# A change to a kernel

A Trainium2 kernel in raw Bass. Each change is traced through the code before it is run; then its result is given, and at the end why.

## The inputs

From the reference program:

~~~python
kernel_name = 'mk_cond_seq_d1_seqx_r2_d9a2a7'
_drawn_inputs = setup_inputs
def setup_inputs(seed: int=0):
    np.random.seed(seed)
    _w = jnp.asarray
    def _rec_inputs():
        import jax
        import jax.numpy as jnp
        _rk = jax.random.key(seed)
        x = -0.000125 + 0.9999 * jax.random.normal(jax.random.fold_in(_rk, 1), (4, 1024, 512), jnp.float32)
        _lenS = 1024 - jax.random.randint(jax.random.fold_in(_rk, 7), (4,), 0, max(1, 1024 // 4) + 1, jnp.int32)
        _lenS2 = 1024 - jax.random.randint(jax.random.fold_in(_rk, 8), (4,), 0, max(1, 1024 // 4) + 1, jnp.int32)
        cond_256 = 0.0061147 + 1.02565 * jax.random.normal(jax.random.fold_in(_rk, 11), (4, 128), jnp.float32)
        return (x, cond_256)
    x, cond_256 = _rec_inputs()
    def _L0_cond_setup():
        import jax, jax.numpy as jnp
        import numpy as np
        DIM = 512
        BN = 128
        H = 128
        DELTA_SCALE = 0.1
        key = jax.random.key(seed)
        ks = jax.random.split(key, 10)
        B, L = (16, 1024)
        def init(k, shape, fan_in):
            bound = 1.0 / np.sqrt(fan_in)
            return jax.random.uniform(k, shape, jnp.float32, -bound, bound)
        return {'x': jax.random.normal(ks[0], (B, L, DIM), jnp.float32), 'h_lang': jax.random.normal(ks[1], (B, H), jnp.float32), 'Wd': init(ks[2], (BN, DIM), DIM), 'bd': init(ks[3], (BN,), DIM), 'Wu': init(ks[4], (DIM, BN), BN), 'bu': init(ks[5], (DIM,), BN), 'Wdd': init(ks[6], (BN * DIM, H), H), 'bdd': init(ks[7], (BN * DIM,), H), 'Wdu': init(ks[8], (DIM * BN, H), H), 'bdu': init(ks[9], (DIM * BN,), H)}
    _L0_cond_all = _L0_cond_setup()
    _L0_cond_in = {k: v for k, v in _L0_cond_all.items() if k in ('Wd', 'bd', 'Wu', 'bu', 'Wdd', 'bdd', 'Wdu', 'bdu')}
    del _L0_cond_all
    return {'x': x, 'cond_256': cond_256, 'L0_cond_Wd': _L0_cond_in['Wd'], 'L0_cond_bd': _L0_cond_in['bd'], 'L0_cond_Wu': _L0_cond_in['Wu'], 'L0_cond_bu': _L0_cond_in['bu'], 'L0_cond_Wdd': _L0_cond_in['Wdd'], 'L0_cond_bdd': _L0_cond_in['bdd'], 'L0_cond_Wdu': _L0_cond_in['Wdu'], 'L0_cond_bdu': _L0_cond_in['bdu']}
def setup_inputs(seed=0):
    import zlib
    import numpy as np
    out = dict(_drawn_inputs(seed))
    spreads = {}
    factors = {'L0_cond_bd': 4.991}
    for name, (base, spread) in spreads.items():
        noise = np.random.default_rng([zlib.crc32(name.encode()), seed]).standard_normal(out[name].shape)
        drawn = base * np.exp(spread * noise) if base else spread * noise
        out[name] = jnp.asarray(drawn.astype(out[name].dtype))
    for name, factor in factors.items():
        out[name] = (out[name] * factor).astype(out[name].dtype)
    return out
~~~

## The kernel

This version passes the check below.

~~~python
from contextlib import ExitStack
import concourse.bass as bass
from concourse import mybir
P = 128
QUAD = 32
B, L, D, N, H = 4, 1024, 512, 128, 128
DELTA_SCALE = 0.1
K = 16
CHUNK_ROWS = P * K
R = H // QUAD
Q = P // QUAD
COLS = K * QUAD
SLOTS = 4
CHUNKS = D * N // CHUNK_ROWS
GROUPS = CHUNKS // SLOTS
GROUP_CHUNKS_LOOPED = 2 * SLOTS
TURNS = CHUNKS // GROUP_CHUNKS_LOOPED
SQ = SLOTS * Q
PART = SQ * B
FILL = SLOTS * P + SQ * B
FILL_STEP = P + Q * B
W_RING = 4
C = D // P
I = L // P
UNIT_I = 2
DOWN_UNITS = B * I // UNIT_I
BATCH_UNITS = I // UNIT_I
BANK_C = 2
BANK_RING = 4
X_BANKS = DOWN_UNITS * C // BANK_C
HALF = D // 2
UP_I = 2
UP_UNITS = B * I // UP_I
X_LAG = 2
XT_RING = 3
DOWN_AT = {j + 3: j for j in range(DOWN_UNITS)}
UP_START = 19
UP_AT_A = {}
UP_AT_B = {}
_v = 0
for _t in range(UP_START, CHUNKS):
    if _t % 4 == 2 and _v < UP_UNITS:
        UP_AT_A[_t] = _v
        _v += 1
    if _v < UP_UNITS:
        UP_AT_B[_t] = _v
        _v += 1
assert _v == UP_UNITS
UP_LAG = 2
BU_AT = 3
BU_DVE_UNITS = UP_UNITS // 2
BU_DVE_AT = CHUNKS - BU_DVE_UNITS // 2
X_PIECES = 2 * B
X_LOAD_AT = {0: 0, **{2 * h + 1: h for h in range(1, X_PIECES)}}
BOTH_FROM = 2
ONE_FROM = 20
def later(count, back):
    return not isinstance(count, int) or count >= back
def hyper_adapter(nc, x, cond, Wd, bd, Wu, bu, Wdd, bdd, Wdu, bdu, out):
    fp32, fp32r = mybir.dt.float32, mybir.dt.float32r
    ALU = mybir.AluOpType
    ACT = mybir.ActivationFunctionType
    wdd_chunks = Wdd.rearrange("(c p k) h -> c p (k h)", p=P, k=K)
    wdu_chunks = Wdu.rearrange("(c p k) h -> c p (k h)", p=P, k=K)
    x_rows = x.rearrange("b (p i) d -> b p i d", p=P)
    out_rows = out.rearrange("b (p i) d -> b p i d", p=P)
    ctx = ExitStack()
    with ctx:
        def sb(name, shape, dt=fp32):
            return ctx.enter_context(nc.sbuf_tensor(name, shape, dt))
        def pb(name, shape, dt=fp32):
            return ctx.enter_context(nc.psum_tensor(name, shape, dt))
        def sem(name):
            return ctx.enter_context(nc.semaphore(name))
        xs = sb("xs", [P, B, I, D])
        w = sb("w", [P, W_RING, K * H])
        tA = sb("tA", [P, 2, 2, COLS])
        tB = sb("tB", [P, 2, 2, COLS])
        hiA = sb("hiA", [P, 2, 2, COLS], fp32r)
        loA = sb("loA", [P, 2, 2, COLS], fp32r)
        hiB = sb("hiB", [P, 2, 2, COLS], fp32r)
        loB = sb("loB", [P, 2, 2, COLS], fp32r)
        g_rows = sb("g_rows", [P, 2, COLS])
        wd_b = sb("wd_b", [P, C, B, N])
        wu_b = sb("wu_b", [P, B, D])
        down = sb("down", [P, B, I, P])
        xt = sb("xt", [P, XT_RING, C, UNIT_I * P])
        base_u = sb("base_u", [P, D])
        st_split = sb("st_split", [P, R, FILL], fp32r)
        ident = sb("ident", [P, P])
        bu_all = sb("bu_all", [P, D])
        bd_col = sb("bd_col", [P, 1])
        h32 = sb("h32", [P, R, B])
        h_hi = sb("h_hi", [P, R, B], fp32r)
        h_lo = sb("h_lo", [P, R, B], fp32r)
        cond_rows = xt[0:B, 0, 0, 0:H].rearrange("b (r i) -> b r i", i=QUAD)
        cond_rep = xt[0:B, 0, 1:3, :].rearrange("b c (r q i) -> b (c r) q i", q=Q, i=QUAD)
        st_full = xs[:, B - 1, 0:3, :].rearrange("p i d -> p (i d)")[:, 0:2 * FILL].rearrange(
            "p (r z) -> p r z", z=FILL)
        base_d = xs[:, B - 1, 3, :].rearrange("p (c n) -> p c n", c=C)
        st_full2 = wd_b[:].rearrange("p c b n -> p (c b n)")[:, 0:FILL].rearrange(
            "p (r z) -> p r z", z=FILL)
        nat = [down[:, b, 0:C, :] for b in range(B)]
        wd_nat, bdd_nat, wu_nat, bdu_nat = nat
        acc = [pb(f"acc{n}", [P, COLS]) for n in range(2)]
        gt = pb("gt", [P, C, P])
        dn = pb("dn", [P, UNIT_I * P])
        bank = [pb(f"bank{n}", [P, UP_I * HALF]) for n in range(BANK_RING)]
        cond_loaded = sem("cond_loaded")
        base_d_loaded = sem("base_d_loaded")
        base_u_loaded = sem("base_u_loaded")
        w_loaded = [sem(f"w_loaded{n}") for n in range(W_RING)]
        x_loaded = [sem(f"x_loaded{h}") for h in range(X_PIECES)]
        ident_zeroed = sem("ident_zeroed")
        ident_ready = sem("ident_ready")
        stationaries_zeroed = sem("stationaries_zeroed")
        cond_spread = sem("cond_spread")
        cond_turned = sem("cond_turned")
        h_copied = sem("h_copied")
        full_ready = sem("full_ready")
        split_ready = sem("split_ready")
        base_summed = sem("base_summed")
        base_turned = sem("base_turned")
        base_ready = sem("base_ready")
        tA_ready = sem("tA_ready")
        tB_ready = sem("tB_ready")
        hiA_ready = sem("hiA_ready")
        hiB_ready = sem("hiB_ready")
        loA_ready = sem("loA_ready")
        loB_ready = sem("loB_ready")
        sumA_done = sem("sumA_done")
        sumB_done = sem("sumB_done")
        g_ready = sem("g_ready")
        g_turned = sem("g_turned")
        part1_added = sem("part1_added")
        group_added = sem("group_added")
        x_turned = sem("x_turned")
        x_copied = sem("x_copied")
        down_summed = sem("down_summed")
        down_ready = sem("down_ready")
        bu_added = sem("bu_added")
        bu_added_late = sem("bu_added_late")
        up_summed = sem("up_summed")
        unit_final = sem("unit_final")
        out_stored = sem("out_stored")
        block = ctx.enter_context(nc.Block())
        def place(st, part, q):
            v = st[QUAD * q:QUAD * (q + 1)].rearrange("p r (s z) -> p r s z", z=FILL_STEP)
            return v[:, :, :, part * PART + q * B:part * PART + (q + 1) * B]
        def unit_x(v):
            half, b, i0 = v // UP_UNITS, v % UP_UNITS // (I // UP_I), v % (I // UP_I) * UP_I
            return xs[:, b, i0:i0 + UP_I, half * HALF:(half + 1) * HALF]
        def unit_bu(v):
            half = v // UP_UNITS
            bu_half = bu_all[:, half * HALF:(half + 1) * HALF]
            return bu_half.unsqueeze(1).to_broadcast([P, UP_I, HALF])
        def spread(h, q, quarters):
            rows = h[QUAD * q:QUAD * (q + 1), 0:quarters]
            return rows.unsqueeze(2).to_broadcast([QUAD, quarters, SLOTS, B])
        @block.sync
        def _(sp):
            def load_chunk(c, chunk, slot):
                if later(c, W_RING):
                    sp.wait_ge(tA_ready, c - W_RING + 1)
                sp.dma_start(w[:, slot, :], chunk).then_inc(w_loaded[slot], 16)
            def load_x(h):
                i = slice(h % 2 * I // 2, (h % 2 + 1) * I // 2)
                sp.dma_start(xs[:, h // 2, i], x_rows[h // 2, :, i]).then_inc(x_loaded[h], 16)
            def turn(it):
                for u in range(GROUP_CHUNKS_LOOPED):
                    c = GROUP_CHUNKS_LOOPED * it + u
                    load_chunk(c, wdd_chunks[c], u % W_RING)
                    if u == 1 and isinstance(it, int):
                        load_base_d()
            def load_base_d():
                sp.dma_start(wd_nat, Wd.rearrange("n (c d) -> n c d", c=C)).then_inc(base_d_loaded, 16)
                sp.dma_start(bdd_nat, bdd.rearrange("(n c d) -> n c d", c=C, d=P)).then_inc(base_d_loaded, 16)
            def load_base_u():
                sp.dma_start(wu_nat, Wu.rearrange("(c d) n -> d c n", c=C)).then_inc(base_u_loaded, 16)
                sp.dma_start(bdu_nat, bdu.rearrange("(c d n) -> d c n", c=C, n=N)).then_inc(base_u_loaded, 16)
                sp.dma_start(bu_all[:], bu.rearrange("(o d) -> o d", o=1).to_broadcast([P, D])
                             ).then_inc(base_u_loaded, 16)
                sp.dma_start(bd_col[:], bd.rearrange("(p o) -> p o", o=1)).then_inc(base_u_loaded, 16)
            sp.dma_start(cond_rows, cond.rearrange("b (r i) -> b r i", i=QUAD)).then_inc(cond_loaded, 16)
            turn(0)
            with sp.Fori(1, TURNS) as it:
                turn(it)
            def store(v, units):
                half, b, i0 = v // UP_UNITS, v % UP_UNITS // (I // UP_I), v % (I // UP_I) * UP_I
                i0 -= (units - 1) * UP_I
                sp.wait_ge(unit_final, v + 1)
                sp.dma_start(out_rows[b, :, i0:i0 + units * UP_I, half * HALF:(half + 1) * HALF],
                             xs[:, b, i0:i0 + units * UP_I, half * HALF:(half + 1) * HALF]
                             ).then_inc(out_stored, 16)
            stores = 0
            at = {t: v for d in (UP_AT_A, UP_AT_B) for t, v in d.items() if v % 4 == 3}
            for t in range(CHUNKS):
                if t in X_LOAD_AT:
                    load_x(X_LOAD_AT[t])
                if t == 1:
                    load_base_u()
                load_chunk(CHUNKS + t, wdu_chunks[t], t % W_RING)
                if t - UP_LAG - W_RING - 1 in at:
                    store(at.pop(t - UP_LAG - W_RING - 1), 4)
                    stores += 1
            for t in sorted(at):
                store(at[t], 4)
                stores += 1
            for v in range(UP_UNITS + 1, 2 * UP_UNITS, 2):
                store(v, 2)
                stores += 1
            sp.wait_ge(out_stored, 16 * stores)
        @block.vector
        def _(dve):
            dve.wait_ge(cond_loaded, 16)
            nc.vector.tensor_copy(cond_rep, cond_rows.unsqueeze(2).to_broadcast([B, R, Q, QUAD])
                                  ).then_inc(cond_spread, 1)
            dve.wait_ge(cond_turned, 1)
            nc.vector.tensor_copy(h32[:], gt[:, 0, 0:R * B].rearrange("p (r b) -> p r b", b=B)
                                  ).then_inc(h_copied, 1)
            dve.wait_ge(h_copied, 1)
            nc.vector.tensor_copy(h_hi[:], h32[:]).then_inc(h_copied, 1)
            dve.wait_ge(h_copied, 2)
            nc.vector.tensor_tensor(h_lo[:], h32[:], h_hi[:].bitcast(fp32), ALU.subtract
                                    ).then_inc(h_copied, 1)
            dve.wait_ge(h_copied, 3)
            dve.wait_ge(stationaries_zeroed, 1)
            for q in range(Q):
                nc.vector.tensor_copy(place(st_full, 0, q), spread(h32, q, 2)).then_inc(full_ready, 1)
            def quarters(slot, r):
                chunk = w[:, slot, :].rearrange("p (k r h) -> p k r h", r=R, h=QUAD)
                return chunk[:, :, r:r + 2, :]
            def transpose_b(c, slot, loaded):
                dve.wait_ge(w_loaded[slot], loaded)
                if later(c, 2):
                    dve.wait_ge(loB_ready, c - 1)
                nc.vector.transpose(tB[:, slot % 2].rearrange("p r (k j) -> p k r j", j=QUAD),
                                    quarters(slot, 2)).then_inc(tB_ready, 1)
            def transpose_a(c, slot):
                if later(c, 2):
                    dve.wait_ge(sumA_done, c - 1)
                nc.vector.transpose(tA[:, slot % 2].rearrange("p r (k j) -> p k r j", j=QUAD),
                                    quarters(slot, 0)).then_inc(tA_ready, 1)
            def add_group(g, parts, base, total):
                dve.wait_ge(g_turned, g + 1)
                nc.vector.tensor_tensor(total, parts[1], base, ALU.add).then_inc(part1_added, 1)
                dve.wait_ge(part1_added, g + 1)
                nc.vector.tensor_tensor(total, parts[0], total, ALU.add).then_inc(group_added, 1)
            def turned_parts():
                v = gt[:].rearrange("p c (a s b) -> p c a s b", s=SQ, b=B)
                return [v[:, :, a] for a in range(2)]
            def add_down_group(g):
                n = bass.ds(g * SQ, SQ)
                total = wd_b[:, :, :, n].rearrange("p c b s -> p c s b")
                base = base_d[:, :, n].unsqueeze(3).to_broadcast([P, C, SQ, B])
                add_group(g, turned_parts(), base, total)
            def add_up_group(g):
                d = slice((g - GROUPS) * D // GROUPS, (g - GROUPS + 1) * D // GROUPS)
                total = wu_b[:, :, d].rearrange("p b (s c) -> p c s b", c=C)
                base = base_u[:, d].rearrange("p (s c) -> p c s", c=C)
                add_group(g, turned_parts(), base.unsqueeze(3).to_broadcast([P, C, SQ, B]), total)
            def turn(it):
                for u in range(GROUP_CHUNKS_LOOPED):
                    c = GROUP_CHUNKS_LOOPED * it + u
                    transpose_b(c, u % W_RING, 16 * (2 * it + u // W_RING + 1))
                    transpose_a(c, u % W_RING)
                    if u == 3 and isinstance(it, int):
                        dve.wait_ge(base_d_loaded, 16 * 2)
                        nc.vector.scalar_tensor_tensor(wd_nat, bdd_nat, DELTA_SCALE, wd_nat,
                                                       ALU.mult, ALU.add).then_inc(base_summed, 1)
                    if u == 3 and not isinstance(it, int):
                        add_down_group(2 * it - 1)
                    if u == SLOTS + 3:
                        if isinstance(it, int):
                            dve.wait_ge(base_ready, 1)
                        add_down_group(2 * it)
            turn(0)
            with dve.Fori(1, TURNS) as it:
                turn(it)
            def add_bu_late(n):
                dve.wait_ge(x_turned, X_BANKS)
                nc.vector.tensor_tensor(unit_x(UP_UNITS + n), unit_x(UP_UNITS + n),
                                        unit_bu(UP_UNITS + n), ALU.add).then_inc(bu_added_late, 1)
            def finish_unit(v):
                place = unit_x(v)
                if UP_UNITS <= v < UP_UNITS + BU_DVE_UNITS:
                    dve.wait_ge(bu_added_late, v - UP_UNITS + 1)
                else:
                    dve.wait_ge(bu_added, v + 1 if v < UP_UNITS else v + 1 - BU_DVE_UNITS)
                dve.wait_ge(up_summed, v + 1)
                nc.vector.tensor_tensor(place, bank[v % BANK_RING][:].rearrange("p (i d) -> p i d", d=HALF),
                                        place, ALU.add).then_inc(unit_final, 1)
            for t in range(CHUNKS):
                c = CHUNKS + t
                transpose_b(c, t % W_RING, 16 * (c // W_RING + 1))
                if BOTH_FROM < t <= ONE_FROM:
                    n = (t - 1) % 2
                    dve.wait_ge(hiA_ready, t - BOTH_FROM)
                    nc.vector.tensor_tensor(loA[:, n], tA[:, n], hiA[:, n].bitcast(fp32),
                                            ALU.subtract).then_inc(loA_ready, 1)
                transpose_a(c, t % W_RING)
                if t == 2:
                    dve.wait_ge(base_u_loaded, 16 * 4)
                    nc.vector.scalar_tensor_tensor(wu_nat, bdu_nat, DELTA_SCALE, wu_nat,
                                                   ALU.mult, ALU.add).then_inc(base_summed, 1)
                if t >= BU_DVE_AT:
                    add_bu_late(t - BU_DVE_AT)
                if t == 2 * SLOTS - 1:
                    dve.wait_ge(base_ready, 2)
                if t % SLOTS == 3:
                    g = c // SLOTS - 1
                    add_down_group(g) if g < GROUPS else add_up_group(g)
                for at in (UP_AT_A, UP_AT_B):
                    if t - UP_LAG in at:
                        finish_unit(at[t - UP_LAG])
            for n in range(CHUNKS - BU_DVE_AT, BU_DVE_UNITS):
                add_bu_late(n)
            for t in range(CHUNKS, CHUNKS + UP_LAG):
                if t == CHUNKS + UP_LAG - 1:
                    add_up_group(2 * GROUPS - 1)
                for at in (UP_AT_A, UP_AT_B):
                    if t - UP_LAG in at:
                        finish_unit(at[t - UP_LAG])
            for v in range(UP_UNITS, 2 * UP_UNITS):
                finish_unit(v)
        @block.scalar
        def _(act):
            act.wait_ge(stationaries_zeroed, 2)
            act.wait_ge(h_copied, 3)
            for q in range(Q):
                nc.scalar.activation(place(st_split, 0, q), spread(h_hi, q, R), ACT.Copy
                                     ).then_inc(split_ready, 1)
                nc.scalar.activation(place(st_split, 1, q), spread(h_lo, q, R), ACT.Copy
                                     ).then_inc(split_ready, 1)
            def round_b(c, slot):
                act.wait_ge(tB_ready, c + 1)
                if later(c, 2):
                    act.wait_ge(sumB_done, c - 1)
                nc.scalar.activation(hiB[:, slot % 2], tB[:, slot % 2], ACT.Copy).then_inc(hiB_ready, 1)
            def copy_group(g, n):
                act.wait_ge(sumA_done, SLOTS * (g + 1))
                act.wait_ge(sumB_done, SLOTS * (g + 1))
                if later(g, 2):
                    act.wait_ge(g_turned, g - 1)
                nc.scalar.activation(g_rows[:, n].rearrange("p (j k) -> p j k", k=K),
                                     acc[n][:].rearrange("p (k j) -> p j k", k=K),
                                     ACT.Copy, scale=DELTA_SCALE).then_inc(g_ready, 1)
            def turn(it):
                for u in range(GROUP_CHUNKS_LOOPED):
                    round_b(GROUP_CHUNKS_LOOPED * it + u, u)
                    if u == 1 and not isinstance(it, int):
                        copy_group(2 * it - 1, 1)
                    if u == 5 and isinstance(it, int):
                        act.wait_ge(base_turned, 1)
                        nc.scalar.activation(base_d[:], bank[0][:].rearrange("p (c n) -> p c n", c=C),
                                             ACT.Copy).then_inc(base_ready, 1)
                    if u == SLOTS + 1:
                        copy_group(2 * it, 0)
            turn(0)
            with act.Fori(1, TURNS) as it:
                turn(it)
            def copy_x(m):
                j, c0 = m // 2, m % 2 * BANK_C
                act.wait_ge(x_turned, m + 1)
                if j >= XT_RING:
                    act.wait_ge(down_summed, j - XT_RING + 1)
                nc.scalar.activation(xt[:, j % XT_RING, c0:c0 + BANK_C, :],
                                     bank[m % BANK_RING][:].rearrange("p (c l) -> p c l", c=BANK_C),
                                     ACT.Copy).then_inc(x_copied, 1)
            def copy_down(j):
                act.wait_ge(down_summed, j + 1)
                b, i0 = j // BATCH_UNITS, j % BATCH_UNITS * UNIT_I
                nc.scalar.activation(down[:, b, i0:i0 + UNIT_I, :],
                                     dn[:].rearrange("p (i l) -> p i l", i=UNIT_I),
                                     ACT.Relu, bias=bd_col[:]).then_inc(down_ready, 1)
            for t in range(CHUNKS):
                c = CHUNKS + t
                round_b(c, t)
                if t >= BOTH_FROM:
                    r = 0 if t < ONE_FROM else 1
                    act.wait_ge(tA_ready, c + 1)
                    act.wait_ge(sumA_done, c - 1)
                    nc.scalar.activation(hiA[:, t % 2, r:2], tA[:, t % 2, r:2], ACT.Copy
                                         ).then_inc(hiA_ready, 1)
                if t == SLOTS + 1:
                    act.wait_ge(base_turned, 2)
                    nc.scalar.activation(base_u[:], gt[:].rearrange("p c n -> p (c n)"), ACT.Copy
                                         ).then_inc(base_ready, 1)
                if 0 <= t - X_LAG < X_BANKS // 2:
                    copy_x(2 * (t - X_LAG))
                    copy_x(2 * (t - X_LAG) + 1)
                if t - 1 in DOWN_AT:
                    copy_down(DOWN_AT[t - 1])
                if t == ONE_FROM - 1:
                    act.wait_ge(stationaries_zeroed, 3)
                    for q in range(Q):
                        nc.scalar.activation(place(st_full2, 0, q), spread(h32, q, 1), ACT.Copy
                                             ).then_inc(full_ready, 1)
                if t % SLOTS == 1:
                    g = c // SLOTS - 1
                    copy_group(g, g % 2)
            copy_group(2 * GROUPS - 1, 1)
        @block.gpsimd
        def _(pool):
            nc.gpsimd.memset(ident[:], 0.0).then_inc(ident_zeroed, 1)
            pool.wait_ge(ident_zeroed, 1)
            nc.gpsimd.affine_select(out=ident[:], in_=ident[:], compare_op=ALU.not_equal, fill=1.0,
                                    base=0, pattern=[[-1, P]], channel_multiplier=1
                                    ).then_inc(ident_ready, 1)
            nc.gpsimd.memset(st_full[:], 0.0).then_inc(stationaries_zeroed, 1)
            nc.gpsimd.memset(st_split[:].bitcast(fp32), 0.0).then_inc(stationaries_zeroed, 1)
            def rest_b(c, slot):
                pool.wait_ge(hiB_ready, c + 1)
                nc.gpsimd.tensor_tensor(loB[:, slot % 2], tB[:, slot % 2], hiB[:, slot % 2].bitcast(fp32),
                                        ALU.subtract).then_inc(loB_ready, 1)
            def turn(it):
                for u in range(GROUP_CHUNKS_LOOPED):
                    rest_b(GROUP_CHUNKS_LOOPED * it + u, u)
            turn(0)
            with pool.Fori(1, TURNS) as it:
                turn(it)
            def add_bu(v):
                nc.gpsimd.tensor_tensor(unit_x(v), unit_x(v), unit_bu(v), ALU.add).then_inc(bu_added, 1)
            for t in range(CHUNKS):
                rest_b(CHUNKS + t, t)
                if t >= ONE_FROM:
                    pool.wait_ge(hiA_ready, t - BOTH_FROM + 1)
                    nc.gpsimd.tensor_tensor(loA[:, t % 2, 1], tA[:, t % 2, 1],
                                            hiA[:, t % 2, 1].bitcast(fp32), ALU.subtract
                                            ).then_inc(loA_ready, 1)
                if t == ONE_FROM - 1:
                    pool.wait_ge(down_summed, DOWN_UNITS)
                    nc.gpsimd.memset(st_full2, 0.0).then_inc(stationaries_zeroed, 1)
                if t == 2:
                    pool.wait_ge(base_u_loaded, 16 * 4)
                if 0 <= t - BU_AT < UP_UNITS:
                    pool.wait_ge(x_turned, 2 * (t - BU_AT + 1))
                    add_bu(t - BU_AT)
            for v in range(UP_UNITS + BU_DVE_UNITS, 2 * UP_UNITS):
                add_bu(v)
        @block.tensor
        def _(pe):
            pe.wait_ge(cond_spread, 1)
            pe.wait_ge(ident_ready, 1)
            for r in range(R):
                last = nc.tensor.transpose(gt[:, 0, r * B:(r + 1) * B],
                                           cond_rep[:, r].rearrange("b q i -> b (q i)"), ident[0:B, 0:B])
            last.then_inc(cond_turned, 1)
            def stationary(st, r, s):
                return st[:, r, s * P:(s + 1) * P]
            def sum_a_full(c, u, a, st):
                s = u % SLOTS
                pe.wait_ge(tA_ready, c + 1)
                nc.tensor.matmul(a, stationary(st, 0, s), tA[:, u % 2, 0], start=s == 0, stop=False)
                nc.tensor.matmul(a, stationary(st, 1, s), tA[:, u % 2, 1], start=False, stop=False
                                 ).then_inc(sumA_done, 1)
            def add_split(a, moving, r, s, start=False, stop=False):
                return nc.tensor.matmul(a, stationary(st_split, r, s), moving, start=start, stop=stop)
            def sum_b(c, u, a, stop):
                s = u % SLOTS
                pe.wait_ge(hiB_ready, c + 1)
                add_split(a, hiB[:, u % 2, 0], 2, s)
                add_split(a, hiB[:, u % 2, 1], 3, s)
                pe.wait_ge(loB_ready, c + 1)
                add_split(a, loB[:, u % 2, 0], 2, s)
                add_split(a, loB[:, u % 2, 1], 3, s, stop=stop).then_inc(sumB_done, 1)
            def turn_group(g, n):
                pe.wait_ge(g_ready, g + 1)
                if later(g, 1):
                    pe.wait_ge(group_added, g)
                for k in range(C):
                    last = nc.tensor.transpose(gt[:, k], g_rows[:, n, k * P:(k + 1) * P], ident[:])
                last.then_inc(g_turned, 1)
            pe.wait_ge(full_ready, Q)
            def turn(it):
                for u in range(GROUP_CHUNKS_LOOPED):
                    c, s, n = GROUP_CHUNKS_LOOPED * it + u, u % SLOTS, u // SLOTS
                    if s == 0 and later(it, 1):
                        pe.wait_ge(g_ready, 2 * it + n - 1)
                    sum_a_full(c, u, acc[n][:], st_full)
                    if u == 0 and isinstance(it, int):
                        pe.wait_ge(split_ready, 2 * Q)
                    sum_b(c, u, acc[n][:], stop=s == SLOTS - 1)
                    if u == 4 and isinstance(it, int):
                        pe.wait_ge(base_summed, 1)
                        for k in range(C):
                            last = nc.tensor.transpose(bank[0][:, k * P:(k + 1) * P], wd_nat[:, k], ident[:])
                        last.then_inc(base_turned, 1)
                    if u == 1 and not isinstance(it, int):
                        turn_group(2 * it - 1, 1)
                    if u == SLOTS + 1:
                        turn_group(2 * it, 0)
            turn(0)
            with pe.Fori(1, TURNS) as it:
                turn(it)
            def turn_x(m):
                j, c0 = m // 2, m % 2 * BANK_C
                b, i0 = j // BATCH_UNITS, j % BATCH_UNITS * UNIT_I
                pe.wait_ge(x_loaded[(b * I + i0) * X_PIECES // (B * I)], 16)
                if m >= BANK_RING:
                    pe.wait_ge(x_copied, m - BANK_RING + 1)
                for n, (c, i) in enumerate((c, i) for c in range(c0, c0 + BANK_C) for i in range(UNIT_I)):
                    last = nc.tensor.transpose(bank[m % BANK_RING][:, n * P:(n + 1) * P],
                                               xs[:, b, i0 + i, c * P:(c + 1) * P], ident[:])
                last.then_inc(x_turned, 1)
            def down_unit(j):
                pe.wait_ge(group_added, GROUPS)
                pe.wait_ge(x_copied, 2 * (j + 1))
                if j >= 1:
                    pe.wait_ge(down_ready, j)
                for c in range(C):
                    last = nc.tensor.matmul(dn[:], wd_b[:, c, j // BATCH_UNITS], xt[:, j % XT_RING, c],
                                            start=c == 0, stop=c == C - 1)
                last.then_inc(down_summed, 1)
            def up_unit(v):
                half, b, i0 = v // UP_UNITS, v % UP_UNITS // (I // UP_I), v % (I // UP_I) * UP_I
                pe.wait_ge(group_added, GROUPS + (half + 1) * GROUPS // 2)
                pe.wait_ge(down_ready, (b * I + i0 + UP_I) // UNIT_I)
                if v == 0:
                    pe.wait_ge(x_copied, X_BANKS)
                if v >= BANK_RING:
                    pe.wait_ge(unit_final, v - BANK_RING + 1)
                for i in range(UP_I):
                    last = nc.tensor.matmul(bank[v % BANK_RING][:, i * HALF:(i + 1) * HALF],
                                            down[:, b, i0 + i], wu_b[:, b, half * HALF:(half + 1) * HALF],
                                            start=True, stop=True)
                last.then_inc(up_summed, 1)
            for t in range(CHUNKS):
                c, s, n = CHUNKS + t, t % SLOTS, t // SLOTS % 2
                if s == 0:
                    pe.wait_ge(g_ready, c // SLOTS - 1)
                pe.wait_ge(tA_ready, c + 1)
                both = BOTH_FROM <= t < ONE_FROM
                if both:
                    pe.wait_ge(hiA_ready, t - BOTH_FROM + 1)
                    add_split(acc[n][:], hiA[:, t % 2, 0], 0, s, start=s == 0)
                    add_split(acc[n][:], hiA[:, t % 2, 1], 1, s)
                    pe.wait_ge(loA_ready, t - BOTH_FROM + 1)
                    add_split(acc[n][:], loA[:, t % 2, 0], 0, s)
                    add_split(acc[n][:], loA[:, t % 2, 1], 1, s).then_inc(sumA_done, 1)
                elif t < BOTH_FROM:
                    sum_a_full(c, t, acc[n][:], st_full)
                else:
                    if t == ONE_FROM:
                        pe.wait_ge(full_ready, 2 * Q)
                    pe.wait_ge(tA_ready, c + 1)
                    nc.tensor.matmul(acc[n][:], stationary(st_full2, 0, s), tA[:, t % 2, 0],
                                     start=s == 0, stop=False)
                if t < X_BANKS // 2:
                    turn_x(2 * t)
                if t in DOWN_AT:
                    down_unit(DOWN_AT[t])
                if t in UP_AT_A:
                    up_unit(UP_AT_A[t])
                if s == 1:
                    g = c // SLOTS - 1
                    if t == SLOTS + 1:
                        pe.wait_ge(base_ready, 2)
                    turn_group(g, g % 2)
                sum_b(c, t, acc[n][:], stop=s == SLOTS - 1 and t < ONE_FROM)
                if t >= ONE_FROM:
                    pe.wait_ge(hiA_ready, t - BOTH_FROM + 1)
                    add_split(acc[n][:], hiA[:, t % 2, 1], 1, s)
                    pe.wait_ge(loA_ready, t - BOTH_FROM + 1)
                    add_split(acc[n][:], loA[:, t % 2, 1], 1, s, stop=s == SLOTS - 1
                              ).then_inc(sumA_done, 1)
                if t < X_BANKS // 2:
                    turn_x(2 * t + 1)
                if t in UP_AT_B:
                    up_unit(UP_AT_B[t])
                if t == SLOTS:
                    pe.wait_ge(base_summed, 2)
                    pe.wait_ge(group_added, GROUPS)
                    for k in range(C):
                        last = nc.tensor.transpose(gt[:, k], wu_nat[:, k], ident[:])
                    last.then_inc(base_turned, 1)
            turn_group(2 * GROUPS - 1, 1)
            for v in range(UP_UNITS, 2 * UP_UNITS):
                up_unit(v)
_INS = ['x', 'cond_256', 'L0_cond_Wd', 'L0_cond_bd', 'L0_cond_Wu', 'L0_cond_bu',
        'L0_cond_Wdd', 'L0_cond_bdd', 'L0_cond_Wdu', 'L0_cond_bdu']
_OUTS = [((B, L, D), 'float32')]
def kernel(**inputs):
    import numpy as _np
    import concourse.bacc as _bacc
    from concourse import mybir as _mybir
    from concourse.bass_utils import run_bass_kernel_spmd as _run
    nc = _bacc.Bacc("TRN2", target_bir_lowering=False, num_devices=1)
    arrays, args = {}, []
    for name in _INS:
        a = _np.ascontiguousarray(inputs[name])
        arrays[f"in_{name}_dram"] = a
        args.append(nc.dram_tensor(f"in_{name}_dram", a.shape, _mybir.dt.from_np(a.dtype), kind="ExternalInput").ap())
    for i, (shape, dtype) in enumerate(_OUTS):
        dt = _mybir.dt.from_np(_np.dtype(dtype))
        args.append(nc.dram_tensor(f"out_{i}_dram", shape, dt, kind="ExternalOutput").ap())
    hyper_adapter(nc, *args)
    r = _run(nc, [arrays], core_ids=[0])
    return r.results[0]["out_0_dram"]
~~~

## The check

Each version is built for the chip and then run in the instruction-level simulator with its race detector on. The run must end, and the outputs must be finite and agree with the reference within bounds. A version can fail by a data race, a semaphore race, a deadlock, NaN or inf, wrong values, a read of memory that it has not written, or a refusal by the build. The simulator fills memory that was never written with NaN and refuses most reads of bytes that still belong to an earlier tile. The race detector takes semaphore waits and drains, with what follows from them, as order. Queue order serves between TensorE's matmuls and transposes, except in the row-tile case below; on another engine it does not order a compute instruction's write after an earlier compute instruction's read, whatever the distance. It also counts as data races, when nothing orders them, two engines on one PSUM bank and 32-partition quadrant, reads included; two matmuls from different row tiles of one tiling mode into one bank and quadrant; and two Pool instructions in which different Q7 cores both read or both write the same 16 partitions, the cores being counted from each operand's start partition. A wait on an engine's compute instruction covers its earlier compute instructions. Most reads of SBUF or PSUM bytes last written under another tensor's name are refused, padding included.

## Change 1, to the kernel above

~~~diff
--- before.py
+++ after.py
@@ -31,9 +31,10 @@
 HALF = D // 2
 UP_I = 2
 UP_UNITS = B * I // UP_I
-X_LAG = 2
+X_TURN_AT = [0,1,2,3,4,5,6,6,7,8,8,9,10,10,11,12]
+X_COPY_AT = [t + 2 for t in X_TURN_AT]
+DOWN_AT = [t + 3 for t in X_TURN_AT]
 XT_RING = 3
-DOWN_AT = {j + 3: j for j in range(DOWN_UNITS)}
 UP_START = 19
 UP_AT_A = {}
 UP_AT_B = {}
@@ -47,13 +48,13 @@
         _v += 1
 assert _v == UP_UNITS
 UP_LAG = 2
-BU_AT = 3
+BU_AT = {v + 3: v for v in range(UP_UNITS)}
 BU_DVE_UNITS = UP_UNITS // 2
 BU_DVE_AT = CHUNKS - BU_DVE_UNITS // 2
 X_PIECES = 2 * B
-X_LOAD_AT = {0: 0, **{2 * h + 1: h for h in range(1, X_PIECES)}}
+X_LOAD_AT = {0:0,2:1,4:2,5:3,6:4,8:5,9:6,11:7}
 BOTH_FROM = 2
-ONE_FROM = 20
+ONE_FROM = 22
 def later(count, back):
     return not isinstance(count, int) or count >= back
 def hyper_adapter(nc, x, cond, Wd, bd, Wu, bu, Wdd, bdd, Wdu, bdu, out):
@@ -386,11 +387,12 @@
                     act.wait_ge(base_turned, 2)
                     nc.scalar.activation(base_u[:], gt[:].rearrange("p c n -> p (c n)"), ACT.Copy
                                          ).then_inc(base_ready, 1)
-                if 0 <= t - X_LAG < X_BANKS // 2:
-                    copy_x(2 * (t - X_LAG))
-                    copy_x(2 * (t - X_LAG) + 1)
-                if t - 1 in DOWN_AT:
-                    copy_down(DOWN_AT[t - 1])
+                for j in range(DOWN_UNITS):
+                    if X_COPY_AT[j] == t:
+                        copy_x(2 * j)
+                        copy_x(2 * j + 1)
+                    if DOWN_AT[j] + 1 == t:
+                        copy_down(j)
                 if t == ONE_FROM - 1:
                     act.wait_ge(stationaries_zeroed, 3)
                     for q in range(Q):
@@ -433,9 +435,9 @@
                     nc.gpsimd.memset(st_full2, 0.0).then_inc(stationaries_zeroed, 1)
                 if t == 2:
                     pool.wait_ge(base_u_loaded, 16 * 4)
-                if 0 <= t - BU_AT < UP_UNITS:
-                    pool.wait_ge(x_turned, 2 * (t - BU_AT + 1))
-                    add_bu(t - BU_AT)
+                if t in BU_AT:
+                    pool.wait_ge(x_turned, 2 * (BU_AT[t] + 1))
+                    add_bu(BU_AT[t])
             for v in range(UP_UNITS + BU_DVE_UNITS, 2 * UP_UNITS):
                 add_bu(v)
         @block.tensor
@@ -546,10 +548,14 @@
                     pe.wait_ge(tA_ready, c + 1)
                     nc.tensor.matmul(acc[n][:], stationary(st_full2, 0, s), tA[:, t % 2, 0],
                                      start=s == 0, stop=False)
-                if t < X_BANKS // 2:
-                    turn_x(2 * t)
-                if t in DOWN_AT:
-                    down_unit(DOWN_AT[t])
+                x_units = [j for j in range(DOWN_UNITS) if X_TURN_AT[j] == t]
+                down_units = [j for j in range(DOWN_UNITS) if DOWN_AT[j] == t]
+                if x_units:
+                    turn_x(2 * x_units[0])
+                if down_units:
+                    down_unit(down_units[0])
+                if len(x_units) > 1:
+                    turn_x(2 * x_units[0] + 1)
                 if t in UP_AT_A:
                     up_unit(UP_AT_A[t])
                 if s == 1:
@@ -564,8 +570,14 @@
                     pe.wait_ge(loA_ready, t - BOTH_FROM + 1)
                     add_split(acc[n][:], loA[:, t % 2, 1], 1, s, stop=s == SLOTS - 1
                               ).then_inc(sumA_done, 1)
-                if t < X_BANKS // 2:
-                    turn_x(2 * t + 1)
+                if len(x_units) == 1:
+                    turn_x(2 * x_units[0] + 1)
+                if len(x_units) > 1:
+                    turn_x(2 * x_units[1])
+                if len(down_units) > 1:
+                    down_unit(down_units[1])
+                if len(x_units) > 1:
+                    turn_x(2 * x_units[1] + 1)
                 if t in UP_AT_B:
                     up_unit(UP_AT_B[t])
                 if t == SLOTS:
~~~

### Trace

1. The diff, hunk by hunk.
 - Constants: `X_LAG` goes. `X_TURN_AT`, `X_COPY_AT` and `DOWN_AT` become lists of 16 (`DOWN_UNITS` = 4·8/2 = 16). These schedule `xt`, `bank[0..3]`, `dn`, `x_turned`, `x_copied`, `down_summed`, `down_ready`.
 - `BU_AT` becomes a dict, `X_LOAD_AT` is denser (DMA into `xs`), and `ONE_FROM` goes from 20 to 22 (`hiA`, `loA`, `st_full2`, `acc`).
 - Scalar queue: one loop over `j` now issues `copy_x` and `copy_down`.
 - Pool queue: `add_bu` is issued by dict lookup.
 - Tensor queue: `turn_x` and `down_unit` follow lists, with up to two units per turn, on both sides of `sum_b`.

2. Tables. Turn by j: 0,1,2,3,4,5,6,6,7,8,8,9,10,10,11,12. Copy by j: 2,3,4,5,6,7,8,8,9,10,10,11,12,12,13,14. `DOWN_AT` by j: 3,4,5,6,7,8,9,9,10,11,11,12,13,13,14,15. Each of the 16 units appears once in each, and the halves 2j and 2j+1 are both issued on either branch of `len(x_units)`. No bank is skipped.

3. `X_LOAD_AT`: does an earlier load overwrite live bytes? `st_full` and `base_d` lie in `xs[:, B - 1, 0:4]`, which is piece 6, now loaded at t=9 instead of 13. By then the sync queue has passed `sp.wait_ge(tA_ready, c - W_RING + 1)` for t=8, that is 37, so `transpose_a` of t=4 is done. It stands behind `add_down_group(7)` at t=3, the last reader of `base_d`. It also waited for `sumA_done` 35, which covers t=2 and so the last `sum_a_full` at t=1. Both readers are finished; the load is ordered.

4. Does each piece arrive for its turn? Unit j needs piece j//2. Piece 3 is issued at 5 for j=6 at 6, piece 4 at 6 for j=8 at 7, piece 5 at 8 for j=10 at 8, piece 7 at 11 for j=14 at 11. `pe.wait_ge(x_loaded[...], 16)` guards each, and the sync queue at t needs only `tA` of t-5. No stall arises here.

5. `ONE_FROM` = 22 is now in the middle of group t=20..23. `start=s == 0` fires at t=20 in the split branch; t=22 and 23 have start False; the stop falls at t=23 in the last `add_split`. The accumulation is whole. On `loA_ready`, the vector engine gives 20 increments (t-1 = 2..21) and Pool the rest. Could Pool's first come early? It waits for `hiA` of t=22, which waits for `tA_ready` of t=22, issued after the vector engine's twentieth `loA`. That closes the question. `st_full2` is zeroed at t=21 behind `down_summed` 16, filled by the scalar engine behind `stationaries_zeroed` 3, and read at t=22 behind `full_ready` 2·Q.

6. `BU_AT` maps t=3..18 to v=0..15, exactly the former window, with the same wait `x_turned >= 2 * (v + 1)`. Turns now come no later than v, so Pool is never asked to wait for a later tensor turn.

7. First trips of the reordered scalar loop. The order inside a turn is now by j, so `copy_down` of a lower j precedes `copy_x` of a higher one. At t=4: `copy_down(0)` comes first, needing `down_summed` 1 from `down_unit(0)` at t=3, then `copy_x` for j=2. On the tensor queue at t=4, `turn_x(8)` needs `x_copied` 5, the first copy of j=2, done in scalar turn 4. `down_unit(0)` was already issued in t=3, so both proceed. The same holds at t=5: `copy_down(1)` needs `down_unit(1)` of t=4, then copies of j=3 free `turn_x(10)`.

8. t=6, the first double turn. `turn_x(12)` needs `x_copied` 9 and `turn_x(13)` needs 10, both from j=4 in scalar turn 6, after `copy_down(2)`, whose `down_unit(2)` is at t=5. `down_unit(3)` between them needs `x_copied` 8 and `down_ready` 3. All are available. After `sum_b`, `turn_x(14)` needs `x_copied` 11 and `turn_x(15)` needs 12: j=5, in scalar turn 7. Can that turn be reached? `round_b` needs `sumB_done` 38 (t=5), `hiA` needs `sumA_done` 38, and `copy_down(3)` needs `down_unit(3)`, already issued in t=6. Yes; turn 7 ends with `x_copied` = 12.

9. t=7 on the tensor queue. `x_units` = [8] and `down_units` = [4]. The code is `turn_x(2 * x_units[0])`, then `down_unit(down_units[0])`. So `turn_x(16)` comes first, and `pe.wait_ge(x_copied, m - BANK_RING + 1)` asks for 13. Copies through j=5 give 12; the thirteenth is `copy_x(12)`, of j=6, at `X_COPY_AT[6]` = 8.

10. Scalar turn 8. Its opening waits can pass: `sumB_done` and `sumA_done` of 39 cover t=6, and the vector engine's turn 8 needs nothing from t=7 sums. Then the loop runs j upwards. At j=4, `DOWN_AT[4] + 1` = 8, so `copy_down(4)` is issued. It starts with `act.wait_ge(down_summed, j + 1)`, that is 5. Only at j=6 would `copy_x(12)` follow.

11. Is `down_summed` 5 obtainable first? Units 0..3 give 4. The fifth comes from `down_unit(4)`, scheduled at t=7 behind `turn_x(16)` in the tensor stream. Thus the tensor engine waits for the thirteenth `x_copied`, which the scalar engine issues after `copy_down(4)`, which waits for `down_unit(4)`, which the tensor engine issues after `turn_x(16)`. No other engine increments `x_copied` or `down_summed`. The cycle is closed. Per the Trainium skill's big picture, each engine has its own instruction stream and synchronises through semaphores; nothing lets either stream pass its wait.

12. Does anything fail before it? The waits up to t=7 match the buffers: `xt` slots are guarded by `down_summed` j-2, banks by `x_copied`, `dn` by `down_ready`. No unordered access was found. The `ONE_FROM` and load changes hold. The cycle depends on program order alone, so it is met on every schedule. The forecast is a hang at tensor turn 7 against scalar turn 8.

Verdict before the run: it deadlocks (chance of passing: 3 in 100).

### Result

The version deadlocked.

~~~text
DeadlockException: Deadlock detected!
simulate(): machine quiescent with 28 timeline(s) still parked — deadlock:
  core 0 I-1321: parked on SemWait { wait: SyncWait { sync_type: semaphore, id: 129, ant_name: Some("hiB_ready"), wait_mode: sem_ge_imm, wait_value: Some(42), wait_reg: None }, receive_overhead_ns: 35 }
  core 0 I-1859: parked on SemWait { wait: SyncWait { sync_type: semaphore, id: 139, ant_name: Some("x_copied"), wait_mode: sem_ge_imm, wait_value: Some(13), wait_reg: None }, receive_overhead_ns: 29 }
  core 0 I-185: parked on SemWait { wait: SyncWait { sync_type: semaphore, id: 126, ant_name: Some("tA_ready"), wait_mode: sem_ge_imm, wait_value: Some(43), wait_reg: None }, receive_overhead_ns: 0 }
[cut]
~~~

## Trying a fix

Steps 9 to 11 found this: `x_copied` 13 is the tensor wait of `turn_x(16)`. Downs must precede turns. The same slip recurs at t=9 and t=11, where `turn_x(22)` and `turn_x(28)` precede `down_unit(7)` and `down_unit(10)`, so both downs of a turn must move.

~~~diff
--- before.py
+++ after.py
@@ -551,8 +551,8 @@
                 x_units = [j for j in range(DOWN_UNITS) if X_TURN_AT[j] == t]
                 down_units = [j for j in range(DOWN_UNITS) if DOWN_AT[j] == t]
+                for j in down_units:
+                    down_unit(j)
                 if x_units:
                     turn_x(2 * x_units[0])
-                if down_units:
-                    down_unit(down_units[0])
                 if len(x_units) > 1:
                     turn_x(2 * x_units[0] + 1)
@@ -575,6 +575,4 @@
                 if len(x_units) > 1:
                     turn_x(2 * x_units[1])
-                if len(down_units) > 1:
-                    down_unit(down_units[1])
                 if len(x_units) > 1:
                     turn_x(2 * x_units[1] + 1)
~~~

At t=7 `down_unit(4)` needs `x_copied` 10 and `down_ready` 4, both supplied by scalar turn 7; then `copy_down(4)` and `copy_x(12)` free `turn_x(16)`. The new risk is t=9, 11 and 13, where the second down waits for the next scalar turn before `sum_b`. That turn's opening needs sums only through t-1, so no cycle returns. Buffer waits are unchanged. A hidden fault in the `ONE_FROM` move remains possible but unlikely. Chance of passing: 88 in 100.

The patched version passed the check.

The patched version passed and was not run on a chip; no hunk was tested alone. It cures, and it moves the second downs from behind `sum_b` to ahead of it, at t=13 too, where no unit is turned and no cycle stood. The first downs of t=9 and t=11 cannot stay behind their turns whatever the scalar order: `turn_x(22)` needs `copy_x(18)`, which waits for `down_summed` 7 from `down_unit(6)`, and `turn_x(28)` needs `down_unit(9)` in the same way. With the first downs moved, issuing `copy_x` before `copy_down`, alternately in double turns, would by the code let the second downs stay (not run), so "must move" is too strong. "both supplied by scalar turn 7" is false: `x_copied` 10 comes from turn 6.

## Why change 1 failed

The rule that decides the case comes from the code: each stream is issued in order, and no wait may stand ahead of an instruction on which its own release depends. The Trainium skill's big picture says engines have their own streams and meet only through semaphores, so a chip would hang too (not run). The passing kernel turned one unit per turn and issued `copy_x` before `copy_down`.

The trace in hindsight. Steps 9 to 11 decided it, and they hold. What they left out is that the same order of turns and downs would have closed a cycle again at t=9 and t=11; the patch moved those downs as well.

The parked `tA_ready` 43 also fits: the vector engine finishes `transpose_a` for t=9, giving 42, and in t=10 stops at `hiA_ready` 8. The wait is then the sync queue's at t=14, so the load of step 3 at t=9 had been issued.

Steps 3 and 5, on the loads and on `ONE_FROM`, agree with the code. The failing run did not reach the turns of step 5. The patched version kept both changes, ran through those turns and passed.

To carry over. When a change moves units between turns of two in-order streams, list for each wait the turn and the position in the turn that issue its increment. Look for a ring-slot wait whose release stands behind an instruction waiting on the stalled stream.
